# A change to a kernel

A Trainium2 kernel in Tile. Each change is traced through the code before it is run; then its result is given, and at the end why.

## The inputs

The reference program's inputs, by name, type and shape:

~~~text
x: float32 [6250, 128]
src: int32 [206250]
dst: int32 [206250]
edge_attr_48: float32 [206250, 48]
L0_gnn_w_self: float32 [128, 128]
L0_gnn_w_neigh: float32 [128, 128]
L0_gnn_b_neigh: float32 [128]
L1_gnn_Wl: float32 [128, 128]
L1_gnn_bl: float32 [128]
L1_gnn_Wr: float32 [128, 128]
L1_gnn_gn_weight: float32 [128]
L1_gnn_gn_bias: float32 [128]
L1_gnn_mean_scale: float32 [128]
L2_gnn_W: float32 [3, 128, 128]
L2_gnn_att_src: float32 [3, 4, 32]
L2_gnn_att_dst: float32 [3, 4, 32]
L2_gnn_bias: float32 [3, 128]
L3_gnn_u: float32 [64, 16]
L3_gnn_W1: float32 [288, 256]
L3_gnn_b1: float32 [256]
L3_gnn_W2: float32 [256, 128]
L3_gnn_b2: float32 [128]
~~~

## The kernel

This version passes the check below. Parts that the changes do not touch are left out, as marked.

~~~python
from contextlib import ExitStack
import numpy as np
import concourse.bass as bass
import concourse.tile as tile
from concourse import mybir
F32 = mybir.dt.float32
F16 = mybir.dt.float16
BF16 = mybir.dt.bfloat16
F8 = mybir.dt.float8e4
I32 = mybir.dt.int32
I8 = mybir.dt.int8
AF = mybir.ActivationFunctionType
OP = mybir.AluOpType
AX = mybir.AxisListType
PSUM = bass.MemoryType.PSUM
DRAM = bass.MemoryType.DRAM
N = 6250
E = 206250
D = 128
P = 128
NB = 49
NP = NB * P
LAST = N - (NB - 1) * P
NG = NP // 2
NT = 25
SR = 12891
BIGD = 8191
HS = 4096.0
EPS = 1e-5
CH = 512
NCH = 13
BT = 16
DE = 48
EP = 1612
PIECE = 72
HALO = 72
SPLIT = 2
NH = 4
HC = 32
HW = 136
NCHK = 32
RB = [(40, 9), (0, 8), (8, 8), (16, 8), (24, 8), (32, 8)]
LOS = 2048.0
AHEAD = 3.0
LATE = 6
ESR = 16.0
TR = 8192
BIG = 3.3e38
def widths(total, step):
    out = []
    o = 0
    while o < total:
        out.append((o, min(step, total - o)))
        o += step
    return out
class K:
    pass
class Load:
    def __init__(self):
        self.p = self.d = self.a = 0.0
    def step(self, p):
        self.p = max(self.p + p, self.d, self.a)
        self.d = max(self.d, self.p - AHEAD)
        self.a = max(self.a, self.p - AHEAD)
    def add(self, d=0.0, a=0.0):
        self.d += d
        self.a += a
    def pick(self, d, a):
        if self.a + a <= self.d + d:
            self.a += a
            return True
        self.d += d
        return False
def build(ctx, tc, a, out, dbg=None):
    nc = tc.nc
    k = K()
    k.nc, k.tc, k.a, k.out, k.dbg = nc, tc, a, out, dbg or {}
    k.const = ctx.enter_context(tc.tile_pool(name="const", bufs=1))
    k.dram = ctx.enter_context(tc.tile_pool(name="dram", bufs=1, space=DRAM))
    constants(k)
    nc_state(k)
    with ExitStack() as s:
        phase_a(k, s)
    with ExitStack() as s:
        gat(k, s)
    general(k)
    return k
def nc_state(k):
    c = k.const
    k.es = [c.tile([P, NH, NB], F32, name=f"es{i}") for i in range(2)]
    k.ed = [c.tile([P, NH, NB], F32, name=f"ed{i}") for i in range(2)]
    k.mh = [c.tile([P, NCHK, NH], F32, name=f"mh{i}") for i in range(2)]
    k.hd = [k.dram.tile([P, NH, NB, 33], F32, name=f"hd{i}") for i in range(3)]
    k.edr = [k.dram.tile([NH * NB, P], F32, name=f"edr{i}") for i in range(3)]
    k.he = k.dram.tile([2, P, NP], F32, name="he")
    k.x2d = k.dram.tile([P, NB, D], F32, name="x2d")
def constants(k):
    nc, c = k.nc, k.const
    k.identf = c.tile([P, P], F32, name="identf")
    with tc_pool(k, "cj", 1) as p:
        jp = p.tile([P, P], I32, name="jp")
        nc.gpsimd.iota(jp, pattern=[[1, P]], base=0, channel_multiplier=-1)
        nc.vector.tensor_scalar(k.identf, jp, 0.0, None, op0=OP.is_equal)
    k.ident16 = c.tile([P, P], F16, name="ident16")
    nc.vector.tensor_copy(k.ident16, k.identf)
    k.negid16 = c.tile([P, P], F16, name="negid16")
    nc.vector.tensor_scalar(k.negid16, k.identf, -1.0, None, op0=OP.mult)
    k.onesf = c.tile([P, P], F32, name="onesf")
    nc.gpsimd.memset(k.onesf, 1.0)
    k.mhalf = c.tile([P, 8], F32, name="mhalf")
    nc.gpsimd.memset(k.mhalf, -0.5)
    def weight(name, shape):
        t = c.tile(shape, F32, name="w_" + name)
        nc.sync.dma_start(t, k.a[name])
        return t
    def row(name, n):
        t = c.tile([P, n], F32, name="r_" + name)
        src = k.a[name]
        nc.sync.dma_start(t, bass.AP(tensor=src.tensor, offset=src.offset, ap=[[0, P], [1, n]]))
        return t
    k.w_self = weight("w_self", [P, P])
    k.w_neigh = weight("w_neigh", [P, P])
    k.wlT = weight("wlT", [P, P])
    k.wrT = weight("wrT", [P, P])
    k.b_neigh = row("b_neigh", P)
    k.bl = row("bl", P)
    k.mean_scale = row("mean_scale", P)
    k.gn_w = row("gn_w", P)
    k.gn_b = row("gn_b", P)
    k.gbias = [row(f"gbias{i}", P) for i in range(3)]
    k.w1 = c.tile([P, 3, 2, P], F32, name="w1")
    w1 = k.a["w1"].rearrange("k (m c) -> k m c", m=2)
    nc.sync.dma_start(k.w1[:, 0], w1[:P])
    nc.sync.dma_start(k.w1[:96, 1], w1[P:P + 96])
    nc.sync.dma_start(k.w1[:48, 2], w1[P + 96:P + 144])
    k.w2 = c.tile([P, 2, P], F32, name="w2")
    nc.sync.dma_start(k.w2, k.a["w2"].rearrange("(m k) c -> k m c", m=2))
    k.b2 = row("b2", P)
    k.hb = c.tile([P, 2], F32, name="hb")
    nc.sync.dma_start(k.hb, k.a["b1"].rearrange("(m p) -> p m", m=2))
    k.wext = []
    with ExitStack() as s:
        q = s.enter_context(tc_pool(k, "cq", 1))
        ps = s.enter_context(tc_pool(k, "cps", 1, space=PSUM))
        w1u = q.tile([16, 2, P], F32, name="w1u")
        nc.sync.dma_start(w1u, w1[P + 144:])
        u0 = q.tile([16, 1], F32, name="u0")
        nc.sync.dma_start(u0, k.a["u"][0:1, :].rearrange("a b -> b a"))
        up = ps.tile([P, 2], F32, name="up")
# ... lines 150 to 152 left out
        for i in range(3):
            w = c.tile([P, HW], F32, name=f"wext{i}")
            wv = w[:, :NH * 33].rearrange("p (h c) -> p h c", c=33)
            nc.sync.dma_start(wv[:, :, :HC], k.a[f"gw{i}"].rearrange("p (h c) -> p h c", c=HC))
            wt = q.tile([P, P], F32, name=f"wt{i}")
            nc.sync.dma_start(wt, k.a[f"gwT{i}"])
            at = q.tile([P, 2 * NH], F32, name=f"att{i}")
            nc.sync.dma_start(at, k.a[f"att{i}"])
            wp = ps.tile([P, 2 * NH], F32, name="wp")
# ... lines 162 to 165 left out
def layer_norm(k, pool, x, nblk, scale, write):
    nc = k.nc
    st = pool.tile([P, nblk, 6], F32, name="ln_st")
    mv = pool.tile([P, nblk, 2], F32, name="ln_mv")
# ... lines 170 to 173 left out
    rs = pool.tile([P, nblk], F32, name="ln_rs")
    nb = pool.tile([P, nblk], F32, name="ln_nb")
# ... lines 176 to 182 left out
def phase_a(k, s):
    nc, tc, a = k.nc, k.tc, k.a
    k.keep = s.enter_context(tc.tile_pool(name="keep", bufs=1))
    keep = k.keep
    xx = k.xx = keep.tile([P, NB, D], F32, name="xx")
    h1 = k.h1 = keep.tile([P, NB, 2, D], F16, name="h1")
    base1 = k.base1 = keep.tile([P, NB, D], F32, name="base1")
# ... lines 190 to 193 left out
    for r in range(6):
        w = 1024 if r < 5 else 1152
        k.adram.append(k.dram.tile([NB, P, w], F8, name=f"adram{r}"))
    with ExitStack() as sa:
        wa = sa.enter_context(tc.tile_pool(name="wa", bufs=1))
        h0 = wa.tile([P, NB, 2, D], F16, name="h0")
        wk = sa.enter_context(tc_pool(k, "wk", 1, side="right"))
        keysT = wk.tile([P, NT, 2, P], F16, name="keysT")
        rdeg = k.const.tile([P, NB], F32, name="rdeg")
# ... lines 203 to 210 left out
def prep_edges(k, s, keysT):
    nc, tc, a = k.nc, k.tc, k.a
    q = s.enter_context(tc.tile_pool(name="pe1", bufs=1))
    q2 = s.enter_context(tc.tile_pool(name="pe2", bufs=2))
    ps = s.enter_context(tc.tile_pool(name="peps", bufs=2, space=PSUM))
    smp = q.tile([P, 13, 16], I32, name="smp")
    nc.scalar.dma_start(smp, a["samples"])
    smf = q.tile([P, 13, 16], F32, name="smf")
    nc.vector.tensor_copy(smf, smp)
    rhs = q.tile([P, 13, 9], F16, name="rhs")
    nc.gpsimd.memset(rhs[:, :, 0:1], 1.0)
    nc.vector.tensor_tensor(rhs[:, :, 1:9], smf[:, :, 0:8], smf[:, :, 8:16], op=OP.subtract)
    half = q.tile([P, 13, 1], I32, name="half")
    nc.vector.tensor_scalar(half, smp[:, :, 0:1], 1, None, op0=OP.logical_shift_right)
    halff = q.tile([P, 13], F32, name="halff")
    nc.vector.tensor_scalar(halff, half[:, :, 0], -1568.0, None, op0=OP.add)
    iog = q.tile([P, NG], F16, name="iog")
    nc.gpsimd.iota(iog, pattern=[[1, NG]], base=-1568, channel_multiplier=0, allow_small_or_imprecise_dtypes=True)
    cps = ps.tile([P, NT, 9], F32, name="cps")
    for cb in range(13):
        cmp = q2.tile([P, NG], F16, name="cmp")
# ... lines 232 to 236 left out
    g2 = q.tile([P, NT], F32, name="g2")
    nc.gpsimd.iota(g2, pattern=[[256, NT]], base=0, channel_multiplier=2, allow_small_or_imprecise_dtypes=True)
    cnt = q.tile([P, NT, 9], F32, name="cnt")
# ... lines 240 to 242 left out
    lt = q.tile([P, NT, 8], F32, name="lt")
    nc.vector.tensor_tensor(lt, cnt[:, :, 1:9], g2[:, :, None].to_broadcast([P, NT, 8]), op=OP.is_lt)
    r0 = q.tile([P, NT], F32, name="r0")
# ... lines 246 to 249 left out
    r0i = q.tile([P, NT], I32, name="r0i")
    nc.vector.tensor_copy(r0i, r0)
    cn = q.tile([P, NT, 3], F32, name="cn")
    for o, w in widths(NT, 5):
        win = q2.tile([P, 5, 2, P], I32, name="win")
# ... lines 255 to 259 left out
        dl = q2.tile([P, 5, P], F32, name="dl")[:, :w]
        nc.vector.tensor_tensor(dl, win[:, :w, 0, :], g2[:, o:o + w, None].to_broadcast(sh), op=OP.subtract)
        for j in range(3):
            lj = q2.tile([P, 5, P], F16, name="lj")[:, :w]
# ... lines 264 to 266 left out
        inv = q2.tile([P, 5, P], F32, name="inv")[:, :w]
        nc.vector.scalar_tensor_tensor(inv, dl, -1.0, dl, op0=OP.add, op1=OP.mult)
        nc.vector.scalar_tensor_tensor(dl, inv, 128.0, dl, op0=OP.mult, op1=OP.add)
        si = q2.tile([P, 5, P], I32, name="si")[:, :w]
        nc.vector.tensor_scalar(si, win[:, :w, 1, :], 7, None, op0=OP.logical_shift_right)
        rk = q2.tile([P, 5, P], F16, name="rk")[:, :w]
        nc.vector.scalar_tensor_tensor(rk, si, 2.0, dl, op0=OP.mult, op1=OP.add)
        si2 = q2.tile([P, 5, P], I32, name="si2")[:, :w]
        nc.vector.tensor_scalar(si2, win[:, :w, 1, :], 127, None, op0=OP.bitwise_and)
        sp = q2.tile([P, 5, P], F16, name="sp")[:, :w]
        nc.vector.tensor_copy(sp, si2)
        for i in range(w):
            tp = ps.tile([P, 2, P], F16, name="tp")
# ... lines 280 to 282 left out
    st = q.tile([P, 2, 2, NT], F32, name="st")
# ... lines 284 to 286 left out
    jq = q.tile([P, 64, 2], F32, name="jq")
    nc.gpsimd.iota(jq, pattern=[[-1, 64], [0, 2]], base=0, channel_multiplier=1, allow_small_or_imprecise_dtypes=True)
    sel = q.tile([P, 2, 2, P], F32, name="sel")
# ... lines 290 to 294 left out
    nd = ps.tile([P, 2, 2, NT], F32, name="nd")
# ... lines 296 to 299 left out
    deg = k.const.tile([P, 50], F32, name="deg")
    end = k.const.tile([P, 50], F32, name="end")
# ... lines 302 to 307 left out
    k.rdegs = k.const.tile([P, NB], F32, name="rdegs")
    nc.vector.tensor_scalar(k.rdegs, k.rdeg, 1.0 / HS, None, op0=OP.mult)
    bad = k.bad = k.const.tile([P, 8], F32, name="bad")
    nc.vector.memset(bad, 0.0)
    f1 = q.tile([P, NT], F32, name="f1")
    f2 = q.tile([P, NT], F32, name="f2")
# ... lines 314 to 319 left out
    f3 = q.tile([P, 50], F32, name="f3")
    nc.vector.tensor_scalar(f3, deg, float(HALO), None, op0=OP.is_gt)
    nc.vector.tensor_reduce(bad[:, 6:7], f3, axis=AX.X, op=OP.max)
def split(k, pool, hs, hl, n):
    nc = k.nc
    nc.scalar.copy(hl[:, :, 0, :], hs)
    nc.vector.tensor_tensor(hl[:, :, 1, :], hs, hl[:, :, 0, :], op=OP.subtract)
def prep_l0(k, s, h0):
    nc, tc = k.nc, k.tc
    q = s.enter_context(tc.tile_pool(name="pl", bufs=2))
    ps = s.enter_context(tc.tile_pool(name="plps", bufs=2, space=PSUM))
    for o, w in widths(NB, 4):
        hs = q.tile([P, 4, D], F32, name="hs")
        def write(b, rs, nb):
            nc.scalar.activation(hs[:, b, :], k.xx[:, o + b, :], AF.Relu, bias=nb, scale=rs)
        layer_norm(k, q, k.xx[:, o:o + w, :], w, HS, write)
        split(k, q, hs[:, :w, :], h0[:, o:o + w, :, :], w)
        run(self_term(k, q, ps, hs, w, k.w_self, k.b_neigh, k.xx[:, o:o + w, :], k.xx[:, o:o + w, :]))
def self_term(k, q, ps, hs, w, wt, bias, add, dst):
    nc = k.nc
    tp = ps.tile([P, 4, P], F32, name="tps")
# ... lines 341 to 343 left out
    hT = q.tile([P, 4, P], F32, name="hT")
    nc.scalar.mul(hT[:, :w, :], tp[:, :w, :], 1.0 / HS)
    yield
    mp = ps.tile([P, 4, P], F32, name="mps")
# ... lines 348 to 350 left out
    if add is None:
        nc.vector.tensor_tensor(dst, mp[:, :w, :], bias[:, None, :].to_broadcast([P, w, P]), op=OP.add)
    else:
        nc.gpsimd.tensor_tensor(add, add, bias[:, None, :].to_broadcast([P, w, P]), op=OP.add)
        nc.vector.tensor_tensor(dst, mp[:, :w, :], add, op=OP.add)
def aggregate(k, ag, a_t, h, o, b0, w):
    nc = k.nc
    cols = slice(b0 * P, (b0 + w) * P)
    for sb in range(NB):
        for i in range(2):
            nc.tensor.matmul(ag[:, cols], h[:, sb, i, :], a_t[:, sb, cols], start=(sb == 0 and i == 0), stop=False,
                             skip_group_check=True)
            if (2 * sb + i) * w % 4 == 0:
                yield
    for b in range(b0, b0 + w):
        for i in range(2):
            nc.tensor.matmul(ag[:, b * P:(b + 1) * P], h[:, o + b, i, :], k.negid16, start=False,
                             stop=(b == b0 + w - 1 and i == 1), skip_group_check=True)
    yield
class Work:
    def __init__(self):
        self.q = []
    def add(self, steps):
        self.q.append(steps)
    def run(self, n=None):
        while self.q and n != 0:
            if next(self.q[0], self) is self:
                self.q.pop(0)
            else:
                n = None if n is None else n - 1
def run(steps, n=None):
    while steps is not None and n != 0:
        if next(steps, steps) is steps:
            return
        n = None if n is None else n - 1
def build_a(k, s, keysT, h0):
    nc, tc = k.nc, k.tc
    c1 = s.enter_context(tc.tile_pool(name="ba1", bufs=1, side="right"))
    ap = s.enter_context(tc.tile_pool(name="baA", bufs=2))
    oh = s.enter_context(tc.tile_pool(name="baO", bufs=2, side="right"))
    q = s.enter_context(tc.tile_pool(name="baQ", bufs=1))
    pm = s.enter_context(tc.tile_pool(name="baM", bufs=2, space=PSUM))
    pg = s.enter_context(tc.tile_pool(name="baG", bufs=2, space=PSUM))
    pp = s.enter_context(tc.tile_pool(name="baP", bufs=1, space=PSUM))
    io = c1.tile([P, P, BT], F16, name="io")
    nc.gpsimd.iota(io, pattern=[[1, P], [0, BT]], base=0, channel_multiplier=0, allow_small_or_imprecise_dtypes=True)
    def onehots(c, at, wb, work, each, ready=None):
        for u in range(wb * 4):
            t, g0 = divmod(c * 256 + u * BT, P)
            L = oh.tile([P, P, BT], F16, name="L")
            R = oh.tile([P, 98, BT], F16, name="R")
            nc.vector.tensor_tensor(R, io[:, :98, :], keysT[:, t, 0, None, g0:g0 + BT].to_broadcast([P, 98, BT]),
                                    op=OP.is_equal)
            nc.vector.tensor_tensor(L, io, keysT[:, t, 1, None, g0:g0 + BT].to_broadcast([P, P, BT]),
                                    op=OP.is_equal)
            for v in range(2):
                M = pm.tile([P, 8, P], F32, name="M")
                for g in range(8):
                    nc.tensor.matmul(M[:, g, :98], L[:, :, v * 8 + g], R[:, :, v * 8 + g], start=True, stop=True,
                                     skip_group_check=True)
                col = u * 32 + v * 16
                nc.scalar.activation(at[:, :, col:col + 16].rearrange("p s (g j) -> p s g j", j=2),
                                     M[:, :, :98].rearrange("p g (s j) -> p s g j", j=2), AF.Copy, saturate=True)
                work.run(each)
            if u % 4 == 3:
                b = u // 4
                blk = at[:, 4 * c + b, b * P:(b + 1) * P]
                nc.vector.tensor_tensor(blk, blk, k.ident16, op=OP.add, saturate=False)
                if ready:
                    ready(b)
        r, h = (c // 2, c % 2) if c < 12 else (5, 2)
        nc.sync.dma_start(k.adram[r][:, :, h * CH:h * CH + wb * P].rearrange("s p w -> p s w"), at[:, :, :wb * P])
        if "A" in k.dbg:
            nc.sync.dma_start(k.dbg["A"][:, :, c * CH:c * CH + wb * P].rearrange("s p w -> p s w"), at[:, :, :wb * P])
    def finish(o, ag, wb):
        agT = q.tile([P, CH], F32, name="agT")
        nc.scalar.copy(agT[:, :wb * P], ag[:, :wb * P])
        yield
        mp = pp.tile([P, 4, P], F32, name="mps")
        for b in range(wb):
            nc.tensor.matmul(mp[:, b, :], agT[:, b * P:(b + 1) * P], k.w_neigh, start=True, stop=True)
        yield
        for b in range(wb):
            nc.vector.scalar_tensor_tensor(k.xx[:, o + b, :], mp[:, b, :], k.rdegs[:, o + b:o + b + 1],
                                           k.xx[:, o + b, :], op0=OP.mult, op1=OP.add)
        yield
        hs = q.tile([P, 4, D], F32, name="hs")
        def write(b, rs, nb):
            nc.scalar.activation(hs[:, b, :], k.xx[:, o + b, :], AF.Relu, bias=nb, scale=rs)
        layer_norm(k, q, k.xx[:, o:o + wb, :], wb, HS, write)
        if "x1" in k.dbg:
            nc.sync.dma_start(k.dbg["x1"][:, o:o + wb, :], k.xx[:, o:o + wb, :])
        yield
        split(k, q, hs[:, :wb, :], k.h1[:, o:o + wb, :, :], wb)
        yield
        yield from self_term(k, q, pp, hs, wb, k.wrT, k.bl, None, k.base1[:, o:o + wb, :])
        nc.vector.scalar_tensor_tensor(k.xx[:, o:o + wb, :], hs[:, :wb, :], 1.0 / HS, k.xx[:, o:o + wb, :],
                                       op0=OP.mult, op1=OP.add)
    work = Work()
    order = [NCH - 1] + list(range(NCH - 1))
    for n, c in enumerate(order):
        wb = min(4, NB - 4 * c)
        at = ap.tile([P, NB, CH], F8, name="at")
        last = n >= NCH - SPLIT
        ag = [pg.tile([P, CH], F32, name="ag") for _ in range(2 if last else 1)]
        def ready(b):
            if last:
                work.add(aggregate(k, ag[b // 3], at, h0, 4 * c, b, 1))
                if b >= 2:
                    o, w = (0, 3) if b == 2 else (3, 1)
                    work.add(finish(4 * c + o, ag[b // 3][:, o * P:], w))
            elif b % 2 or wb == 1:
                w = min(wb, 2)
                work.add(aggregate(k, ag[0], at, h0, 4 * c, b + 1 - w, w))
                if b == wb - 1:
                    work.add(finish(4 * c, ag[0], wb))
        onehots(c, at, wb, work, 2 if last else 2, ready)
    work.run()
def edge_scans(k, s):
    nc, a = k.nc, k.a
    q1 = s.enter_context(tc_pool(k, "es1", 1, side="right"))
    q3 = s.enter_context(tc_pool(k, "es3", 3, side="right"))
    q2 = s.enter_context(tc_pool(k, "es2", 2, side="right"))
    k.esum = k.dram.tile([P, EP, DE], F32, name="esum")
    k.emax = k.dram.tile([P, EP, DE], F32, name="emax")
    pieces = [(o - HALO, w) for o, w in widths(HALO + EP, PIECE)]
    assert pieces[1][0] == 0
    W = PIECE + 1
    fs = q1.tile([P, len(pieces), W], BF16, name="fs")
    fx = q1.tile([P, len(pieces), W], BF16, name="fx")
    src = a["edge_attr"]
    def load(i):
        o, n = pieces[i]
        mx = q3.tile([P, W, DE], F32, name="mx")
        nc.gpsimd.dma_start(mx[:, 1:n + 1, :].rearrange("p n f -> p (n f)"),
                            bass.AP(tensor=src.tensor, offset=src.offset + (o + HALO) * DE,
                                    ap=[[EP * DE, P], [1, n * DE]]))
        return mx
    def flags():
        n1 = HALO + EP + 1
        seq = q2.tile([P, W, DE], F32, name="sm").rearrange("p n f -> p (n f)")[:, :n1].bitcast(I32)
        nc.sync.dma_start(seq, a["dseq"])
        lt = q2.tile([P, W, DE], F32, name="sm").rearrange("p n f -> p (n f)")[:, :n1 - 1]
        nc.vector.tensor_tensor(lt, seq[:, 1:], seq[:, :-1], op=OP.is_lt)
        nc.vector.tensor_reduce(k.bad[:, 1:2], lt, axis=AX.X, op=OP.max)
        nc.vector.memset(fs, 0.0)
        m = (len(pieces) - 1) * PIECE
        nc.vector.tensor_tensor(fs[:, :len(pieces) - 1, 1:], seq[:, 1:m + 1].rearrange("p (i n) -> p i n", n=PIECE),
                                seq[:, :m].rearrange("p (i n) -> p i n", n=PIECE), op=OP.is_equal)
        n = pieces[-1][1]
        nc.vector.tensor_tensor(fs[:, len(pieces) - 1, 1:n + 1], seq[:, m + 1:m + n + 1], seq[:, m:m + n], op=OP.is_equal)
        nc.vector.tensor_scalar(fx, fs, 2.0, -1.0, op0=OP.mult, op1=OP.add)
        nc.vector.tensor_scalar(fx, fx, BIG, None, op0=OP.mult)
    nxt = load(0)
    flags()
    yield
    psm = pmx = None
    for i, (o, n) in enumerate(pieces):
        mx = nxt
        if i + 1 < len(pieces):
            nxt = load(i + 1)
        sm = q2.tile([P, W, DE], F32, name="sm")
        for t, prev, c0, f, op0, op1 in ((sm, psm, 0.0, fs, OP.mult, OP.add), (mx, pmx, -BIG, fx, OP.min, OP.max)):
            if prev is None:
                nc.vector.memset(mx[:, 0, :], c0)
            else:
                nc.vector.tensor_copy(mx[:, 0, :], prev)
            for c in range(DE):
                nc.vector.tensor_tensor_scan(t[:, :n + 1, c], f[:, i, :n + 1], mx[:, :n + 1, c], c0, op0=op0, op1=op1)
                if c % 4 == 3:
                    yield
            if o >= 0:
                nc.gpsimd.dma_start((k.esum if t is sm else k.emax)[:, o:o + n, :], t[:, 1:n + 1, :])
        psm, pmx = sm[:, n, :], mx[:, n, :]
        yield
def tc_pool(k, name, bufs, **kw):
    return k.tc.tile_pool(name=name, bufs=bufs, **kw)
def phase_b(k, s):
    pp = s.enter_context(tc_pool(k, "bP", 2, space=PSUM))
    p1 = s.enter_context(tc_pool(k, "bS", 1, space=PSUM))
    sums = p1.tile([P, 4, P], F32, name="sums")
    sqs = p1.tile([P, 4, P], F32, name="sqs")
    qs = s.enter_context(tc_pool(k, "bsh", 1))
    k.shift = qs.tile([P, P], F32, name="shift")
    scans = edge_scans(k, s)
    run(scans, 1)
    with ExitStack() as s1:
        second_layer(k, s1, pp, sums, sqs, scans)
    q = s.enter_context(tc_pool(k, "bN", 2))
    q1 = s.enter_context(tc_pool(k, "bN1", 1))
    pg = s.enter_context(tc_pool(k, "bNP", 4, space=PSUM))
    graph_norm(k, q1, q, pg, sums, sqs, scans)
    run(scans)
def second_layer(k, s, pp, sums, sqs, scans):
    nc = k.nc
    ap = s.enter_context(tc_pool(k, "bA", 6))
    q = s.enter_context(tc_pool(k, "bQ", 2))
    pg = s.enter_context(tc_pool(k, "bG", 2, space=PSUM))
    q1 = s.enter_context(tc_pool(k, "bQ1", 1))
    m8 = q1.tile([P, 1], F32, name="m8")
    nc.vector.memset(m8, -8.0)
    over = q1.tile([P, NCH * 7], F32, name="over")
    f = k.base1
    for c in range(NCH):
        wb = min(4, NB - 4 * c)
        o = 4 * c
        r, h = (c // 2, c % 2) if c < 12 else (5, 2)
        ag = pg.tile([P, CH], F32, name="ag")
        for t in range(7):
            at = ap.tile([P, 7, CH], F8, name="at")
            nc.sync.dma_start(at[:, :, :wb * P],
                              k.adram[r][7 * t:7 * t + 7, :, h * CH:h * CH + wb * P].rearrange("s p w -> p s w"))
            junk = q1.tile([P, 7, CH], F8, name="junk")
            nc.scalar.activation(junk[:, :, :wb * P], at[:, :, :wb * P], AF.Relu, bias=m8,
                                 accum_out=over[:, c * 7 + t:c * 7 + t + 1], saturate=False)
            for i in range(7):
                for v in range(2):
# ... lines 568 to 574 left out
        agT = q.tile([P, CH], F32, name="agT")
        nc.scalar.copy(agT[:, :wb * P], ag[:, :wb * P])
        mp = pp.tile([P, 4, P], F32, name="mps")
# ... lines 578 to 584 left out
        if c == 0:
            m0 = pp.tile([P, 4, P], F32, name="mps")
# ... lines 587 to 589 left out
        df = q.tile([P, 4, P], F32, name="df")
        nc.gpsimd.tensor_tensor(df[:, :wb, :], fv, k.shift[:, None, :].to_broadcast([P, wb, P]), op=OP.subtract)
        nc.scalar.activation(df[:, :wb, :], df[:, :wb, :], AF.Square)
        for acc, t in ((sums, fv), (sqs, df[:, :wb, :])):
            if wb == 4:
                nc.tensor.matmul(acc, k.onesf, t, start=(c == 0), stop=False, skip_group_check=True)
            else:
                nc.tensor.matmul(acc[:, 0, :], k.onesf[:LAST, :], t[:LAST, 0, :], start=False, stop=True,
                                 skip_group_check=True)
    nc.vector.tensor_reduce(k.bad[:, 2:3], over, axis=AX.X, op=OP.max)
def graph_norm(k, q1, q, pp, sums, sqs, scans):
    nc = k.nc
    f = k.base1
    def row(name):
        return q1.tile([P, P], F32, name=name)
# ... lines 605 to 624 left out
    mv = q1.tile([P, NB, 2], F32, name="mv")
    rs = q1.tile([P, NB], F32, name="rs")
    nb = q1.tile([P, NB], F32, name="nb")
    def one(o, w):
        bc = [P, w, P]
        x = k.xx[:, o:o + w, :]
        nc.gpsimd.tensor_tensor(f[:, o:o + w, :], f[:, o:o + w, :], va[:, None, :].to_broadcast(bc), op=OP.mult)
        nc.vector.tensor_tensor(x, x, t[:, None, :].to_broadcast(bc), op=OP.add)
        nc.vector.tensor_tensor(x, x, f[:, o:o + w, :], op=OP.add)
        nc.sync.dma_start(k.x2d[:, o:o + w, :], x)
        st = q.tile([P, 3, 6], F32, name="ln_st")
        for b in range(w):
            nc.vector.bn_stats(st[:, b, :], x[:, b, :])
        for b in range(w):
            nc.vector.bn_aggr(mv[:, o + b, :], st[:, b, :])
    def two(o, w):
        r = rs[:, o:o + w]
        nc.gpsimd.tensor_scalar(r, mv[:, o:o + w, 1], EPS, None, op0=OP.add)
        nc.gpsimd.tensor_tensor(r, r, k.mhalf[:, :w], op=OP.pow)
    def three(o, w, chunk):
        nc.vector.scalar_tensor_tensor(nb[:, o:o + w], mv[:, o:o + w, 0], -1.0, rs[:, o:o + w], op0=OP.mult, op1=OP.mult)
        hs = q.tile([P, 3, D], F32, name="hs2")
        for b in range(w):
            nc.scalar.activation(hs[:, b, :], k.xx[:, o + b, :], AF.Relu, bias=nb[:, o + b:o + b + 1],
                                 scale=rs[:, o + b:o + b + 1])
        return project(k, q, pp, hs, o, w, 0, chunk)
# ... lines 651 to 671 left out
def project(k, q, ps, hs, o, w, layer, chunk):
    nc = k.nc
    tp = ps.tile([P, 4, P], F32, name="mps")
    hT = q.tile([P, 3, P], F32, name="phT")
# ... lines 676 to 682 left out
    mp = ps.tile([P, 4, P], F32, name="mps").rearrange("p a b -> p (a b)")[:, :3 * HW].rearrange(
# ... lines 684 to 687 left out
    hc = q.tile([P, 3, HW], F32, name="phc")
# ... lines 689 to 714 left out
def layer_terms(k, pools, layer):
# ... lines 716 to 720 left out
    st = c.tile([P, 3 * NH], F32, name="st")
    nc.vector.tensor_reduce(st[:, 0:NH], es, axis=AX.X, op=OP.max)
    nc.vector.tensor_reduce(st[:, 2 * NH:], k.mh[j][:, :k.nchunk, :].rearrange("p c h -> p h c"), axis=AX.X, op=OP.max)
    v.nes = c.tile([P, NH, NB], F32, name="nes")
    nc.vector.tensor_scalar(v.nes, es, -1.0, None, op0=OP.mult)
    nc.vector.tensor_reduce(st[:, NH:2 * NH], v.nes, axis=AX.X, op=OP.max)
    t1 = pools.ps.tile([P, 4, P], F32, name="mps")
    nc.tensor.transpose(t1[:12, 0, :], st, k.identf)
    mx = c.tile([12, 1], F32, name="mx12")
    nc.vector.tensor_reduce(mx, t1[:12, 0, :], axis=AX.X, op=OP.max)
    dg = c.tile([12, 12], F32, name="dg")
    nc.vector.tensor_scalar(dg, k.identf[:12, :12], mx, None, op0=OP.mult)
    nc.tensor.matmul(t1[:, 1, :12], k.onesf[:12, :], dg, start=True, stop=True)
    mb = c.tile([P, 12], F32, name="mb")
# ... lines 735 to 737 left out
    rg = c.tile([P, NH], F32, name="rg")
# ... lines 739 to 741 left out
    cc = c.tile([P, NH], F32, name="cc")
# ... lines 743 to 745 left out
    M = mb[:, 0:NH, None].to_broadcast(bc)
    cb = cc[:, :, None].to_broadcast(bc)
    tm = c.tile([P, NH, NB], F32, name="tm")
    v.EF = c.tile([P, 2, NH, NB], F32, name="EF")
    E, F = v.EF[:, 0], v.EF[:, 1]
    v.eb = c.tile([P, NH, NB], F32, name="eb")
    v.fb = c.tile([P, NH, NB], F32, name="fb")
# ... lines 753 to 757 left out
    for u in range(2):
        t2 = pools.ps.tile([P, 4, P], F32, name="mps")
        nc.tensor.transpose(t2[:98, 0, :], ed.rearrange("p h b -> p (h b)")[:, u * 98:u * 98 + 98], k.identf)
        er = c.tile([98, P], F32, name="er")
        nc.scalar.copy(er, t2[:98, 0, :])
        nc.sync.dma_start(k.edr[layer][u * 98:u * 98 + 98, :], er)
    z = c.tile([P, NH, NB], F32, name="z")
# ... lines 765 to 770 left out
def source_load(k, q, layer, v, h):
    hc = q.tile([P, NB, 33], F32, name="hc")
    k.nc.sync.dma_start(hc, k.hd[layer][:, h, :, :])
    k.nc.vector.tensor_copy(hc[:, :, HC], v.hx[:, h:h + 1].to_broadcast([P, NB]))
    return hc
def source_terms(k, q, v, hc, x, h, t):
    nc = k.nc
    sh = [P, 7, 2, 33]
    vt = q.tile(sh, F32, name="vt")
    nc.vector.tensor_tensor(vt, hc[:, 7 * t:7 * t + 7, None, :].to_broadcast(sh),
                            v.EF[:, :, h, 7 * t:7 * t + 7].rearrange("p e b -> p b e")[:, :, :, None].to_broadcast(sh),
                            op=OP.mult)
    xv = x[:, h].rearrange("p b e l c -> p (b e) l c")
    vt = vt.rearrange("p b e c -> p (b e) c")
    nc.scalar.mul(xv[:, :, 0, :], vt, 1.0 / LOS)
    nc.vector.scalar_tensor_tensor(xv[:, :, 1, :], xv[:, :, 0, :], -LOS, vt, op0=OP.mult, op1=OP.add)
    k.load.add(1.1, 0.57)
def gat_layer(k, pools, layer):
    nc = k.nc
    v = layer_terms(k, pools, layer)
    X = [pools.X.tile([P, NH, 7, 2, 2, 33], F16, name=f"X{t}") for t in range(7)]
    with ExitStack() as s:
        q = s.enter_context(tc_pool(k, "gq", 1))
        q2 = s.enter_context(tc_pool(k, "gq2", 2)) if layer < 2 else None
        qx = pools.q
        k.chunk = 0
        load = k.load = Load()
        side = done = None
        extra = edge_part(k, s, pools) if layer == 0 else None
        q3 = s.enter_context(tc_pool(k, "gq3", 2)) if layer == 2 else None
        for r, (b0, nb) in enumerate(RB):
            first, last = r == 0, r == len(RB) - 1
            W = nb * P
            ad = k.adram[b0 // 8]
            A = []
            for t in range(7):
                at = pools.A.tile([P, 7, 9 * P], F8, name="at")
                nc.sync.dma_start(at[:, :, :W], ad[7 * t:7 * t + 7].rearrange("s p w -> p s w"))
                A.append(at)
            U = q.tile([P, 9, NH, 2, 33], F32, name="U")
            T = q.tile([P, 9, NH, 33], F32, name="T")
            o = q.tile([P, 9, P], F32, name="o")[:, :nb]
            if first:
                tf = (x for h in range(NH) for x in leaky_head(k, pools, A, X, T, nb, h))
                units, over = NH * (NB + LATE + 1), NH * NB
            else:
                tf = leaky_part(k, pools, A, X, T, nb)
                units, over = nb * NB + 2 * LATE + 1, (NH - 1) * NB - 8 if last else NH * NB
            every = 8 if layer < 2 else 7
            for h in range(NH):
                if last and h == NH - 1:
                    run(side)
                    run(tf)
# ... lines 824 to 828 left out
                eb = pools.ed.tile([P, 9 * P], F32, name="edb")[:, :W]
# ... lines 830 to 833 left out
                for sb in range(NB):
# ... lines 835 to 841 left out
                    m = pools.m.tile([P, 9 * P], I8, name="m")[:, :W]
                    if load.pick(0.13 + W * 5.2e-4, 0.187 + W * 8.33e-4):
                        nc.scalar.activation(m, eb, AF.Sign, bias=nes, scale=-1.0)
                    else:
                        nc.vector.tensor_scalar(m, eb, nes, -1.0, op0=OP.is_gt, op1=OP.mult)
                    G = pools.G.tile([P, 9 * P], F8, name="G")[:, :W]
# ... lines 848 to 856 left out
                    n0 = h * NB + sb
                    lag = 3 if first else 0
                    if lag <= n0 < over:
                        run(tf, units * (n0 + 1) // over - units * n0 // over)
# ... lines 861 to 867 left out
            run(side)
            if last:
                evacuate(k, *done)
                run(combine(k, q, layer, v, b0, nb, U, T, o, NH - 1, NH))
                side = None
            else:
                side = combine(k, q, layer, v, b0, nb, U, T, o, 0, NH)
            if layer < 2:
                after = forward(k, q2, pools.ps, o, b0, nb, layer + 1)
            else:
                after = mlp(k, pools, q3, q, o, b0, nb)
            side = (x for g in (side, after) if g for x in g)
        run(side)
        run(extra)
def evacuate(k, U, hp, h, nb):
    nc = k.nc
    for g in range(3):
        n = min(3, nb - 3 * g)
        pv = hp[g][:, :n * 132].rearrange("p (b e l c) -> p b e l c", e=2, l=2, c=33)
        uv = U[:, 3 * g:3 * g + n, h, :, :]
        nc.scalar.mul(uv, pv[:, :, :, 1, :], 1.0 / LOS)
        nc.vector.tensor_tensor(uv, uv, pv[:, :, :, 0, :], op=OP.add)
        k.load.add(0.3, 0.36)
def bank(pools):
    return pools.ps.tile([P, 4, P], F32, name="mps").rearrange("p a b -> p (a b)")
def forward(k, q, ps, o, b0, nb, layer):
    for x, w in widths(nb, 3):
        yield from project(k, q, ps, o[:, x:x + w, :], b0 + x, w, layer, k.chunk)
        k.chunk += 1
# ... lines 897 to 917 left out
    def finish(b, tp):
        pv = tp.rearrange("p h (l c) -> p h l c", l=2)
        nc.scalar.mul(T[:, b, :, :], pv[:, :, 1, :], 1.0 / LOS)
        nc.vector.tensor_tensor(T[:, b, :, :], T[:, b, :, :], pv[:, :, 0, :], op=OP.add)
        k.load.add(0.25, 0.3)
# ... lines 923 to 937 left out
def combine(k, q, layer, v, b0, nb, U, T, o, h0, h1):
# ... lines 939 to 941 left out
    UE, UF = U[:, :nb, h0:h1, 0, :], U[:, :nb, h0:h1, 1, :]
    sh = [P, nb, n, 33]
    def tgt(e):
        return e[:, h0:h1, b0:b0 + nb].rearrange("p h b -> p b h")[:, :, :, None].to_broadcast(sh)
# ... lines 946 to 957 left out
    rd = q.tile([P, 9, NH], F32, name="rd")[:, :nb, :n]
# ... lines 959 to 968 left out
    e = q.tile([P, 9, P], F32, name="e")[:, :nb, :n * HC]
# ... lines 970 to 981 left out
def edge_part(k, s, pools):
# ... lines 983 to 985 left out
    idf = q1.tile([P, NB], F32, name="idf")
    nc.vector.tensor_scalar(idf, k.end[:, :NB], -1.0, 0.0, op0=OP.add, op1=OP.max)
    idi = q1.tile([P, NB], I32, name="idi")
    nc.vector.tensor_copy(idi, idf)
    has = q1.tile([P, NB], F32, name="has")
# ... lines 991 to 993 left out
    for o, w in widths(NB, 4):
        f1 = q1.tile([96, 4, P], F32, name="f1")
        f2 = q1.tile([48, 4, P], F32, name="f2")
        for b in range(w):
            g = q.tile([P, 3, DE], F32, name="g")
# ... lines 999 to 1005 left out
            tp = pools.ps.tile([P, 4, P], F32, name="mps")
# ... lines 1007 to 1012 left out
        for m in range(2):
            hp = pools.ps.tile([P, 4, P], F32, name="mps")
# ... lines 1015 to 1017 left out
            he = q.tile([P, 4, P], F32, name="he")
# ... lines 1019 to 1021 left out
def mlp(k, pools, q, q1, ov, b0, nb):
    nc = k.nc
    x2 = q1.tile([P, 9, P], F32, name="e")[:, :nb]
# ... lines 1025 to 1027 left out
    for o, w in widths(nb, 4):
        x3 = ov[:, o:o + w, :]
        hs = q.tile([P, 4, P], F32, name="h3")
        def write(b, rs, nb_):
            nc.scalar.activation(hs[:, b, :], x3[:, b, :], AF.Relu, bias=nb_, scale=rs)
# ... lines 1033 to 1035 left out
        tp = pools.ps.tile([P, 4, P], F32, name="mps")
# ... lines 1037 to 1039 left out
        hT = q.tile([P, 4, P], F32, name="h3T")
# ... lines 1041 to 1046 left out
        hid = q.tile([P, 2, 4, P], F32, name="hid")
        nc.sync.dma_start(hid[:, :, :w, :].rearrange("p m b n -> p m (b n)"),
                          k.he[:, :, (b0 + o) * P:(b0 + o + w) * P].rearrange("m p n -> p m n"))
        hp = [pools.ps.tile([P, 4, P], F32, name="mps") for _ in range(2)]
# ... lines 1051 to 1058 left out
        op = pools.ps.tile([P, 4, P], F32, name="mps")
# ... lines 1060 to 1063 left out
        y = q.tile([P, 4, P], F32, name="h3")
# ... lines 1065 to 1074 left out
def general(k):
    nc, tc = k.nc, k.tc
    with ExitStack() as s:
        q = s.enter_context(tc_pool(k, "fl", 1))
        ps = s.enter_context(tc_pool(k, "flp", 1, space=PSUM))
        b1 = q.tile([P, 1], F32, name="b1")
        nc.vector.tensor_reduce(b1, k.bad, axis=AX.X, op=OP.max)
        tp = ps.tile([1, P], F32, name="tp")
        nc.tensor.transpose(tp, b1, k.identf)
        b2 = q.tile([1, 1], F32, name="b2_")
        nc.vector.tensor_reduce(b2, tp, axis=AX.X, op=OP.max)
        nc.vector.tensor_scalar(b2, b2, 0.0, None, op0=OP.is_gt)
        bi = q.tile([1, 1], I32, name="bi")
# ... lines 1088 to 1092 left out
class General:
    def __init__(self, k, s):
        self.k, self.nc, self.tc = k, k.nc, k.tc
        self.q1 = s.enter_context(tc_pool(k, "ge1", 1))
        self.q = s.enter_context(tc_pool(k, "ge2", 2))
        self.ps = s.enter_context(tc_pool(k, "geP", 1, space=PSUM))
        self.z = self.q1.tile([P, HW], F32, name="gz")
        self.nc.vector.memset(self.z, 0.0)
        d = k.dram
        self.t = {n: d.tile([TR if n in ("agg", "dm", "s", "es", "em") else NP, w], F32, name="t_" + n) for n, w in
                  (("h", 132), ("agg", 132), ("x", D), ("f", D), ("he", HW), ("dm", 8), ("s", 132),
                   ("es", DE), ("em", DE), ("o", D))}
    def blocks(self, body, n=NB):
        with self.tc.For_i(0, n, 1) as i:
            body(lambda t: t[bass.ds(i * P, P), :])
    def zero(self, name, value=None):
        w = self.t[name].shape[1]
        if value is not None:
            z = self.q1.tile([P, HW], F32, name="gv")
            self.nc.vector.memset(z, value)
        else:
            z = self.z
        self.blocks(lambda at: self.nc.sync.dma_start(at(self.t[name]), z[:, :w]), TR // P)
    def load(self, src, w, name):
        t = self.q.tile([P, w], F32, name="l_" + name)
        self.nc.sync.dma_start(t, src)
        return t
    def norm(self, x, name):
        h = self.q.tile([P, 1, D], F32, name="n_" + name)
        def write(b, rs, nb):
            self.nc.scalar.activation(h[:, b, :], x, AF.Relu, bias=nb, scale=rs)
        layer_norm(self.k, self.q, x[:, None, :], 1, 1.0, write)
        return h[:, 0, :]
    def turn(self, x, w=P):
        tp = self.ps.tile([P, P], F32, name="gtp")
        self.nc.tensor.transpose(tp[:w, :], x, self.k.identf)
        t = self.q.tile([P, P], F32, name="gturn")
        self.nc.vector.tensor_copy(t[:w, :], tp[:w, :])
        return t
    def store_h(self, at, h):
        nc = self.nc
        r = self.q.tile([P, 132], F32, name="hrow")
        nc.vector.memset(r[:, D:], 1.0)
        nc.vector.tensor_copy(r[:, :D], h)
        nc.sync.dma_start(at(self.t["h"]), r)
    def edges(self, body):
        nc, k = self.nc, self.k
        win = k.a["windows"].rearrange("r (s p) -> r s p", s=2)
        with self.tc.For_i(0, EP, 1) as i:
            ix = self.q.tile([P, 2], I32, name="ix")
            for j in range(2):
                nc.sync.dma_start(ix[:, j:j + 1], win[bass.ds(i * 8, 1), j, :].rearrange("a p -> p a"))
            df = self.q.tile([P, 1], F32, name="df")
            nc.vector.tensor_copy(df, ix[:, 0:1])
            tp = self.ps.tile([P, P], F32, name="gtp")
            nc.tensor.transpose(tp, df.to_broadcast([P, P]), k.identf)
            S = self.q.tile([P, P], F32, name="S")
            nc.vector.tensor_scalar(S, tp, df, None, op0=OP.is_equal)
            body(i, ix[:, 0:1], ix[:, 1:2], S)
    def gather(self, name, ix):
        t = self.q.tile([P, self.t[name].shape[1]], F32, name="g_" + name)
        self.nc.gpsimd.indirect_dma_start(out=t, out_offset=None, in_=self.t[name],
                                          in_offset=bass.IndirectOffsetOnAxis(ap=ix, axis=0))
        return t
    def scatter(self, name, ix, t):
        self.nc.gpsimd.indirect_dma_start(out=self.t[name], out_offset=bass.IndirectOffsetOnAxis(ap=ix, axis=0),
                                          in_=t, in_offset=None)
    def add_rows(self, name, di, S, v):
        w = self.t[name].shape[1]
        cp = self.ps.tile([P, HW], F32, name="cp")
        self.nc.tensor.matmul(cp[:, :w], S, v, start=True, stop=True)
        old = self.gather(name, di)
        self.nc.vector.tensor_tensor(old, old, cp[:, :w], op=OP.add)
        self.scatter(name, di, old)
    def max_cols(self, S, v, w):
        nc = self.nc
        neg = self.q.tile([P, P], F32, name="neg")
        nc.vector.tensor_scalar(neg, S, -1.0, BIG, op0=OP.add, op1=OP.mult)
        r = self.q.tile([P, w], F32, name="mxr")
        for f in range(w):
            tp = self.ps.tile([P, P], F32, name="gtp")
            nc.tensor.transpose(tp, v[:, f:f + 1].to_broadcast([P, P]), self.k.identf)
            t = self.q.tile([P, P], F32, name="mxt")
# ... lines 1176 to 1179 left out
    def sum_h(self):
        self.zero("agg")
        self.edges(lambda i, di, si, S: self.add_rows("agg", di, S, self.gather("h", si)))
    def neighbours(self, at):
        nc = self.nc
        g = self.load(at(self.t["agg"]), 132, "agg")
        rc = self.q.tile([P, 1], F32, name="rc")
        nc.vector.tensor_scalar(rc, g[:, D:D + 1], 1.0, None, op0=OP.max)
        nc.vector.reciprocal(rc, rc)
        nc.vector.tensor_scalar(g[:, :D], g[:, :D], rc, None, op0=OP.mult)
        return g, rc
    def two(self, h, wh, g, wg, bias):
        nc = self.nc
        mp = self.ps.tile([P, P], F32, name="gmp")
        hT = self.turn(h)
        nc.tensor.matmul(mp, hT, wh, start=True, stop=False)
        gT = self.turn(g)
        nc.tensor.matmul(mp, gT, wg, start=False, stop=True)
        y = self.q.tile([P, P], F32, name="two")
        nc.vector.tensor_tensor(y, mp, bias, op=OP.add)
        return y
    def col_sum(self, acc, t, at):
        nc = self.nc
        va = self.load(at(self.k.a["valid"]), 1, "valid")
        nc.vector.tensor_scalar(t, t, va, None, op0=OP.mult)
        mp = self.ps.tile([P, P], F32, name="gmp")
        nc.tensor.matmul(mp, self.k.onesf, t, start=True, stop=True)
        nc.vector.tensor_tensor(acc, acc, mp, op=OP.add)
    def heads(self, at, x, layer):
        nc = self.nc
        xT = self.turn(x)
        mp = self.ps.tile([P, HW], F32, name="cp")
        nc.tensor.matmul(mp, xT, self.k.wext[layer], start=True, stop=True)
        he = self.q.tile([P, HW], F32, name="herow")
        nc.vector.tensor_copy(he, mp)
        nc.sync.dma_start(at(self.t["he"]), he)
        dm = self.q.tile([P, 8], F32, name="dmrow")
        nc.vector.tensor_copy(dm[:, :NH], he[:, 132:])
        self.score(dm[:, NH:], he, dm)
        nc.sync.dma_start(at(self.t["dm"]), dm)
    def score(self, out, he, dm):
        nc = self.nc
        e = self.q.tile([P, NH], F32, name="score")
        nc.vector.tensor_tensor(e, he[:, :132].rearrange("p (h c) -> p h c", c=33)[:, :, HC], dm[:, :NH], op=OP.add)
        nc.vector.scalar_tensor_tensor(out, e, 0.2, e, op0=OP.mult, op1=OP.max)
    def weigh(self, he, dm):
        nc = self.nc
        p = self.q.tile([P, NH], F32, name="pw")
        self.score(p, he, dm)
        nc.vector.tensor_tensor(p, p, dm[:, NH:], op=OP.subtract)
        nc.scalar.activation(p, p, AF.Exp)
        v = self.q.tile([P, 132], F32, name="vw")
        vv = v.rearrange("p (h c) -> p h c", c=33)
        nc.vector.tensor_tensor(vv, he[:, :132].rearrange("p (h c) -> p h c", c=33),
                                p[:, :, None].to_broadcast([P, NH, 33]), op=OP.mult)
        nc.vector.tensor_copy(vv[:, :, HC], p)
        return v
    def go(self):
        k, nc, q1, q, t = self.k, self.nc, self.q1, self.q, self.t
        a = k.a
        acc = q1.tile([P, P], F32, name="gacc")
        acc2 = q1.tile([P, P], F32, name="gacc2")
        half = q1.tile([P, P], F32, name="ghalf")
# ... lines 1243 to 1247 left out
        def first(at):
            x = self.load(at(a["x"]), D, "x")
            g, _ = self.neighbours(at)
            y = self.two(self.norm(x, "h"), k.w_self, g[:, :D], k.w_neigh, k.b_neigh)
            nc.vector.tensor_tensor(y, y, x, op=OP.add)
            nc.sync.dma_start(at(t["x"]), y)
            self.store_h(at, self.norm(y, "h1"))
        self.blocks(first)
        self.sum_h()
        def second(at):
            h = self.load(at(t["h"]), 132, "h")
            g, _ = self.neighbours(at)
            f = self.two(h[:, :D], k.wrT, g[:, :D], k.wlT, k.bl)
            nc.scalar.activation(f, f, AF.Gelu)
            nc.sync.dma_start(at(t["f"]), f)
            f2 = q.tile([P, P], F32, name="f2")
            nc.vector.tensor_copy(f2, f)
            self.col_sum(acc, f2, at)
        self.blocks(second)
        nc.vector.scalar_tensor_tensor(acc, acc, 1.0 / N, k.mean_scale, op0=OP.mult, op1=OP.mult)
        def third(at):
            f = self.load(at(t["f"]), D, "f")
            nc.vector.tensor_tensor(f, f, acc, op=OP.subtract)
            f2 = q.tile([P, P], F32, name="f2")
            nc.vector.tensor_tensor(f2, f, f, op=OP.mult)
            self.col_sum(acc2, f2, at)
# ... lines 1274 to 1278 left out
        def fourth(at):
            f = self.load(at(t["f"]), D, "f")
            x = self.load(at(t["x"]), D, "x")
            h = self.load(at(t["h"]), 132, "h")
            nc.vector.tensor_tensor(f, f, acc, op=OP.subtract)
            nc.vector.tensor_tensor(f, f, acc2, op=OP.mult)
            nc.vector.tensor_tensor(f, f, k.gn_b, op=OP.add)
            nc.vector.tensor_tensor(f, f, h[:, :D], op=OP.add)
            nc.vector.tensor_tensor(f, f, x, op=OP.add)
            nc.sync.dma_start(at(t["x"]), f)
            self.heads(at, self.norm(f, "h"), 0)
# ... lines 1290 to 1294 left out
        def edge_rows(i, di, si, S):
            v = q.tile([P, DE], F32, name="ev")
            nc.sync.dma_start(v, a["edge_attr"][bass.ds(i * P + HALO, P), :])
            self.add_rows("es", di, S, v)
            r = self.max_cols(S, v, DE)
            old = self.gather("em", di)
            nc.vector.tensor_tensor(old, old, r, op=OP.max)
            self.scatter("em", di, old)
        self.edges(edge_rows)
        self.blocks(self.last)
        nc.sync.dma_start(k.out, t["o"][:N, :])
    def attention(self, layer):
        nc, q, t = self.nc, self.q, self.t
        def maxima(i, di, si, S):
            he = self.gather("he", si)
            dm = self.gather("dm", di)
            e = q.tile([P, NH], F32, name="esc")
            self.score(e, he, dm)
            r = self.max_cols(S, e, NH)
            nc.vector.tensor_tensor(dm[:, NH:], dm[:, NH:], r, op=OP.max)
            self.scatter("dm", di, dm)
        self.edges(maxima)
        self.zero("s")
        def loops(at):
            he = self.load(at(t["he"]), HW, "he")
            dm = self.load(at(t["dm"]), 8, "dm")
            nc.sync.dma_start(at(t["s"]), self.weigh(he, dm))
        self.blocks(loops)
        def sums(i, di, si, S):
            self.add_rows("s", di, S, self.weigh(self.gather("he", si), self.gather("dm", di)))
        self.edges(sums)
        def finish(at):
            s = self.load(at(t["s"]), 132, "s").rearrange("p (h c) -> p h c", c=33)
            r = q.tile([P, NH], F32, name="rs")
            nc.vector.reciprocal(r, s[:, :, HC])
            o = q.tile([P, D], F32, name="go")
            nc.vector.tensor_tensor(o.rearrange("p (h c) -> p h c", c=HC), s[:, :, :HC],
                                    r[:, :, None].to_broadcast([P, NH, HC]), op=OP.mult)
            nc.vector.tensor_tensor(o, o, self.k.gbias[layer], op=OP.add)
            e = q.tile([P, D], F32, name="ge")
            nc.vector.tensor_scalar(e, o, 0.0, None, op0=OP.min)
            nc.scalar.activation(e, e, AF.Exp)
            nc.vector.tensor_scalar(o, o, 0.0, -1.0, op0=OP.max, op1=OP.add)
            nc.vector.tensor_tensor(o, o, e, op=OP.add)
            if layer < 2:
                self.heads(at, o, layer + 1)
            else:
                x = self.load(at(t["x"]), D, "x")
                nc.vector.tensor_tensor(x, x, o, op=OP.add)
                nc.sync.dma_start(at(t["x"]), x)
        self.blocks(finish)
    def last(self, at):
# ... lines 1347 to 1350 left out
        has = q.tile([P, 1], F32, name="has_")
        nc.vector.tensor_scalar(has, g[:, D:D + 1], 1.0, None, op0=OP.min)
        v = q.tile([P, 3, DE], F32, name="v3")
# ... lines 1354 to 1358 left out
        f1 = q.tile([96, P], F32, name="f1_")
        f2 = q.tile([48, P], F32, name="f2_")
        nc.vector.tensor_copy(f1, self.turn(v[:, :2, :].rearrange("p a b -> p (a b)"), 96)[:96, :])
        nc.vector.tensor_copy(f2, self.turn(v[:, 2, :], 48)[:48, :])
        op = self.ps.tile([P, P], F32, name="gop")
        for m in range(2):
            hp = self.ps.tile([P, P], F32, name="gmp")
# ... lines 1366 to 1368 left out
            hid = q.tile([P, P], F32, name="hid_")
            nc.scalar.activation(hid, hp, AF.Relu, bias=k.hb[:, m:m + 1])
            nc.tensor.matmul(op, hid, k.w2[:, m, :], start=(m == 0), stop=(m == 1))
        y = q.tile([P, P], F32, name="gy")
# ... lines 1373 to 1400 left out
        at = np.zeros((NH, HC, 2, NH), np.float32)
# ... lines 1402 to 1417 left out
def kernel(**inputs):
# ... lines 1419 to 1422 left out
    for name, v in layout(inputs).items():
        arrays["in_" + name] = v
        args[name] = nc.dram_tensor("in_" + name, v.shape, mybir.dt.from_np(v.dtype), kind="ExternalInput").ap()
    out = nc.dram_tensor("out_0", (N, D), F32, kind="ExternalOutput").ap()
# ... lines 1427 to 1432 left out
~~~

## The check

Each version is built for the chip and then run in the instruction-level simulator with its race detector on. The run must end, and the outputs must be finite and agree with the reference within bounds. A version can fail by a data race, a semaphore race, a deadlock, NaN or inf, wrong values, a read of memory that it has not written, or a refusal by the build. The simulator fills memory that was never written with NaN and refuses most reads of bytes that still belong to an earlier tile. Tile gives a tile its slot at its first write; tiles of one tag take their slots in the order in which the code first writes them, while other ready work may be reordered; a deadlock over slots is found when the kernel is built. The race detector takes semaphore waits and drains, with what follows from them, as order. Queue order serves between TensorE's matmuls and transposes, except in the row-tile case below; on another engine it does not order a compute instruction's write after an earlier compute instruction's read, whatever the distance. It also counts as data races, when nothing orders them, two engines on one PSUM bank and 32-partition quadrant, reads included; two matmuls from different row tiles of one tiling mode into one bank and quadrant; and two Pool instructions in which different Q7 cores both read or both write the same 16 partitions, the cores being counted from each operand's start partition. A wait on an engine's compute instruction covers its earlier compute instructions. Most reads of SBUF or PSUM bytes last written under another tensor's name are refused, padding included.

## Change 1, to the kernel above

~~~diff
--- before.py
+++ after.py
@@ -34,7 +34,7 @@
 EP = 1612
 PIECE = 72
 HALO = 72
-SPLIT = 2
+SPLIT = 13
 NH = 4
 HC = 32
 HW = 136
~~~

### Trace

1. The diff has one hunk. `SPLIT = 2` becomes `SPLIT = 13`. It is read only in `build_a`, at `last = n >= NCH - SPLIT`. That touches the number of `ag` tiles (PSUM pool `baG`, 2 bufs), the column widths given to `aggregate`, and the `finish` items queued in `work`. Names and operand dtypes do not change.

2. Value of `last`. With `NCH = 13` the test was `n >= 11` and is now `n >= 0`, so it is true on all 13 trips. `order` is [12, 0, 1, ..., 11]. `work.run(each)` gets 2 on either side, so its budget does not change.

3. A middle trip, n=5, c=4, wb=4. `ag` holds two tiles. `ready(0)`, `ready(1)` and `ready(2)` queue aggregates into `ag[0]` at columns 0:128, 128:256 and 256:384, and b=2 adds `finish(16, ag[0][:, 0:], 3)`. `ready(3)` aggregates into `ag[1]` at 384:512 and adds `finish(19, ag[1][:, 384:], 1)`. Blocks 16 to 19 are each finished once. The last trip, c=11, covers blocks 44 to 47 the same way, as before.

4. Does a later `start=True` spoil the earlier columns of `ag[0]`? The PSUM page of the Trainium skill says that the flag clears bits over the bank and leaves data alone. `Work` is first-in first-out, so group b=0 has issued its `negid16` matmuls before group b=1 starts. No group is reopened, and the sums survive.

5. Can the slots lock up? A chunk gives 16 × 2 calls of 2 steps, 64 in all. Old work was two aggregates of 49+1 yields plus at least 6 for `finish`, about 106. New work is four of 25+1, or 104, plus two finishes, about 116. Both lag, so `at` of c+2 waits for aggregates written later in the code. Those aggregates need their own `at`, `h0`, the constant `negid16` and an `ag` slot, and are free to be scheduled earlier. `ag` tiles are taken in order: ag0 of c, ag1 of c, ag0 of c+1. Each is freed by its own `finish`, which precedes the next in the queue. No cycle appears.

6. Space. `ag` stays at one bank per slot with 2 slots; `hs` and `agT` keep fixed shapes; the `layer_norm` tiles see widths 3 and 1 in place of 4. Nothing grows.

7. The first trip, n=0, c=12: wb = min(4, 49-48) = 1. `range(wb * 4)` gives u = 0..3, so `ready` is called once, with b=0. Formerly `last` was false and `elif b % 2 or wb == 1` ran, with `if b == wb - 1` queueing `finish(48, ag[0], 1)`. Now the `last` arm runs: the aggregate is queued, and `if b >= 2` is false. Does another line finish block 48? `finish` is added only inside `ready`, and the closing `work.run()` merely drains the queue. Every other c reaches at most block 47. Block 48 is never finished. The unused `ag[1]` of this trip has no write, so it takes no slot.

8. What block 48 loses. `finish` holds the printed `split(..., k.h1[:, o:o + wb, :, :], wb)`, and `self_term` with destination `k.base1[:, o:o + wb, :]`. Both slices at block 48 stay unwritten, and `xx[:, 48]` lacks its neighbour term and the hs addition. Lines 190 to 193, just after these tiles are made, are left out; no printed line fills them.

9. Who reads them? `second_layer` takes `f = k.base1`, and at c=12 the printed `t[:LAST, 0, :]` enters the `sums` matmul. The lines forming `fv` and the layer's matmuls on `h1` are left out. Printed `graph_norm` multiplies `f[:, o:o + w, :]` and adds it to `xx`, so `base1` of block 48 matters in any case.

10. Stale bytes or virgin bytes? `h1` and `base1` take 25088 bytes per partition each in `keep`. Earlier freed pools `cj` and `cq` hold only a few KiB, while the missing slices lie at the ends of the two large tiles. Overlap with an older tile is unlikely, so the fill there would be NaN. A matmul with `onesf` then spreads it to all partitions of `sums`, and through the statistics to every node.

11. Weighing. The skipped `finish` for block 48 is certain on every schedule. It should show as NaN when phase B consumes the missing block. A refused read is the second possibility, if the bytes carry another tile's name; plain wrong values would need a hidden fill. No race or deadlock was found ahead of it.

Verdict before the run: it produces NaN or inf (chance of passing: 3 in 100).

### Result

The version read memory that it had not written, or went out of bounds.

~~~text
RuntimeError: Attempt to read data for sbuf tensor h1_174 (id: 46) accessed memory that's uninitialized
~~~

## Trying a fix

Steps 7 and 8 found this fault. The uninitialized tensor `h1_174` (id 46) is the tile `h1`, whose block 48 lost its `finish`. The repair can queue that `finish` in the `last` arm of `ready` when `wb` is 1, which keeps `SPLIT = 13`.

~~~diff
--- before.py
+++ after.py
@@ -457,6 +457,6 @@
             if last:
                 work.add(aggregate(k, ag[b // 3], at, h0, 4 * c, b, 1))
-                if b >= 2:
-                    o, w = (0, 3) if b == 2 else (3, 1)
+                if b >= 2 or wb == 1:
+                    o, w = (3, 1) if b == 3 else (0, min(wb, 3))
                     work.add(finish(4 * c + o, ag[b // 3][:, o * P:], w))
             elif b % 2 or wb == 1:
~~~

For c=12 the call `ready(0)` now queues `finish(48, ag[0][:, 0:], 1)`, which fills block 48 of `h1`, `base1` and `xx`. The pairs (0, 3) and (3, 1) stay for four-block chunks, so blocks 0 to 47 are finished as before. No tile or bank is added, and the failing version already passed the build. A slot deadlock or a race that the refused read hid remains possible, but the `ag` order is still first-in first-out. Chance of passing: 91 in 100.

The patched version passed the check.

The patched version passed; it was not run on a chip. The run confirms that queueing `finish` for c=12 cures the fault, and that no race stood behind it. The refused read could not have hidden a slot deadlock, as the try says: such a deadlock is found when the kernel is built, and the failing version had already passed the build. Only one made by the added `finish` was still open, and the patched version has none. The try's "No tile or bank is added" is also too wide: the `finish` of block 48 makes tiles of its own, such as `agT` and `hs`, but in tags whose slots the pools already hold. `SPLIT = 13` and the pairs (0, 3) and (3, 1) stay, so nothing of the change is given up and no order is added beyond block 48's own work. The condition could also be written `b == 2 or b == wb - 1`; the test `b == wb - 1` of the `elif` arm alone would drop the `finish` of the first three blocks.

## Why change 1 failed

The rule that decides the case is that the simulator refuses most reads of memory before it is written, this read of `h1` among them; it comes from the check and the message. Before the change, `SPLIT = 2` sent c=12 to `elif b % 2 or wb == 1`, where `b == wb - 1` queued `finish(48, ag[0], 1)`.

A chip would be harmed too, by the code: `LAST` = 6250 - 6144 = 106 real nodes lose their `h1`, `base1` and `xx` updates. Not run on a chip.

The trace in hindsight. The forecast was not right: it named NaN, while the result is a refused read of unwritten memory. The cause, however, was the real one. Step 7 decided it: wb=1, b=0, no `finish` for block 48.

Step 10's fill of NaN agrees with the check, but its next step, that a matmul with `onesf` "then spreads it", is false as the way of failing: the simulator stopped at a read of `h1`, as uninitialized. Step 11's "should show as NaN" is false likewise, and so is its condition for a refused read, "if the bytes carry another tile's name": never-written bytes were enough.

The result settles that lines 190 to 193 do not fill all of `h1`. Step 9 left the `h1` reader open, since its lines are left out; a `second_layer` matmul remains likely only. Step 5's finding of no slot lock-up is borne out: such a deadlock is found when the kernel is built, and the patched version, with block 48's `finish` queued as well, ran to its end. Its "Each is freed by its own `finish`" is false for c=12 in the failing version, whose `ag[0]` has no `finish`; the patched version makes it true.

To carry over. When a constant sends a short chunk (here wb=1) through a branch meant for full ones, run its index conditions for that chunk and check that its finishing write is still queued. If it is not, the simulator may refuse a read of those unwritten bytes, as it did here, before any NaN spreads.
